# A change to a kernel

A Trainium2 kernel in Tile. Each change is traced through the code before it is run; then its result is given, and at the end why.

## The inputs

From the reference program:

~~~python
kernel_name = 'mk_adaln_ffn_d1_seqx_r2_fff9f0'
~~~

The reference program's inputs, by name, type and shape:

~~~text
x: float32 [4, 1024, 512]
cond_256: float32 [4, 128]
L0_cond_q_right: float32 [4, 128]
L0_cond_spectral_gate: float32 [1, 1, 1, 128]
L0_ffn_gate_w: float32 [8, 512]
L0_ffn_fc1_w: float32 [8, 2048, 512]
L0_ffn_fc1_b: float32 [8, 1, 2048]
L0_ffn_fc2_w: float32 [8, 2048, 512]
L0_ffn_fc2_b: float32 [8, 1, 512]
~~~

## The kernel

This version passes the check below.

~~~python
from contextlib import ExitStack
import concourse.bass as bass
import concourse.tile as tile
from concourse import mybir
from concourse.masks import make_identity, make_upper_triangular
from concourse._compat import with_exitstack
F32 = mybir.dt.float32
BF16 = mybir.dt.bfloat16
I32 = mybir.dt.int32
AF = mybir.ActivationFunctionType
ALU = mybir.AluOpType
AX = mybir.AxisListType
PSUM = bass.MemoryType.PSUM
P = 128
D = 512
NJ = 4
E = 8
K = 2
H = 2048
N = 4096
NT = N // P
CAP = K * (N // E)
NS = E * CAP // P
HALF = 512
HG = 256
NG = H // HG
NHC = H // P
EPS = 1e-8
SIGN_L = ((1, -1, -1, -1), (1, 1, -1, 1), (1, 1, 1, -1), (1, -1, 1, 1))
SIGN_R = ((1, 1, 1, 1), (-1, 1, -1, 1), (-1, 1, 1, -1), (-1, -1, 1, 1))
@with_exitstack
def kernel_body(
    ctx: ExitStack,
    tc: tile.TileContext,
    x: bass.AP,
    xt: bass.AP,
    quat: bass.AP,
    gw: bass.AP,
    b1: bass.AP,
    w1: bass.AP,
    w2: bass.AP,
    b2: bass.AP,
    out: bass.AP,
):
    nc = tc.nc
    V = nc.vector
    const = ctx.enter_context(tc.tile_pool(name="const", bufs=1))
    wpool = ctx.enter_context(tc.tile_pool(name="wpool", bufs=10))
    dram = ctx.enter_context(tc.tile_pool(name="dram", bufs=1, space=bass.MemoryType.DRAM))
    choice = dram.tile([N, 4], F32, name="choice")
    q_sb = const.tile([P, 9], F32, name="q_sb")
    gw_sb = const.tile([P, NJ, E], F32, name="gw_sb")
    b1_sb = const.tile([P, E, NHC], F32, name="b1_sb")
    nc.scalar.dma_start(q_sb, quat)
    nc.scalar.dma_start(gw_sb, gw)
    nc.scalar.dma_start(b1_sb, b1)
    ident = const.tile([P, P], F32, name="ident")
    make_identity(nc, ident)
    M = const.tile([P, NJ, NJ], F32, name="M")
    slot_tok = const.tile([P, NS], I32, name="slot_tok")
    slot_add = const.tile([P, NS], I32, name="slot_add")
    def load_w1(e):
        tiles = []
        for g in range(NG):
            t = wpool.tile([P, NJ, HG], F32, tag="w1", name=f"w1_{e}_{g}")
            nc.sync.dma_start(t, w1[e, g])
            tiles.append(t)
        return tiles
    def load_w2(e):
        tiles = []
        for g in range(NG):
            t = wpool.tile([P, 2, D], F32, tag="w2", name=f"w2_{e}_{g}")
            nc.sync.dma_start(
                t, w2[e, g * HG : (g + 1) * HG, :].rearrange("(c p) d -> p c d", p=P)
            )
            tiles.append(t)
        return tiles
    with ExitStack() as rctx:
        rp = rctx.enter_context(tc.tile_pool(name="rp", bufs=1))
        xp = rctx.enter_context(tc.tile_pool(name="xp", bufs=3))
        oh = rctx.enter_context(tc.tile_pool(name="oh", bufs=2))
        rps = rctx.enter_context(tc.tile_pool(name="rps", bufs=1, space=PSUM))
        upper = rp.tile([P, P], BF16, name="upper")
        make_upper_triangular(nc, upper, 1.0, diag=False)
        ones = rp.tile([P, P], BF16, name="ones")
        nc.gpsimd.memset(ones, 1.0)
        def iota(shape, pattern, base, mult, name):
            i = rp.tile(shape, I32, name=name + "_i")
            nc.gpsimd.iota(i, pattern=pattern, base=base, channel_multiplier=mult)
            f = rp.tile(shape, F32, name=name)
            V.tensor_copy(f, i)
            return f
        lane = iota([P, P], [[1, P]], 0, 0, "lane")
        part = iota([P, 1], [[1, 1]], 0, 1, "part")
        rev = iota([P, E], [[-1, E]], E, 0, "rev")
        blk0 = iota([P, E], [[CAP // P, E]], 0, 0, "blk0")
        tno = iota([P, K, NT], [[0, K], [1, NT]], 0, 0, "tno")
        place = iota([P, CAP // P], [[P, CAP // P]], 0, 1, "place")
        qs = q_sb[:, 0:8].rearrange("p (s c) -> p s c", s=2)
        sq = rp.tile([P, 2, NJ], F32, name="sq")
        V.tensor_tensor(sq, qs, qs, ALU.mult)
        ss = rp.tile([P, 2], F32, name="ss")
        V.tensor_reduce(ss, sq, AX.X, ALU.add)
        V.tensor_scalar(ss, ss, EPS, None, ALU.add)
        rt = rp.tile([P, 2], F32, name="rt")
        nc.scalar.activation(rt, ss, AF.Sqrt)
        rr = rp.tile([P, 2], F32, name="rr")
        V.reciprocal(rr, rt)
        rt2 = rp.tile([P, 2], F32, name="rt2")
        V.tensor_tensor(rt2, ss, rr, ALU.mult)
        V.tensor_tensor(rt2, rt2, rt, ALU.add)
        V.tensor_scalar(rt2, rt2, 0.5, None, ALU.mult)
        V.reciprocal(rr, rt2)
        qn = rp.tile([P, 2, NJ], F32, name="qn")
        V.tensor_tensor(qn, qs, rr.unsqueeze(2).to_broadcast([P, 2, NJ]), ALU.mult)
        L = rp.tile([P, NJ, NJ], F32, name="L")
        R = rp.tile([P, NJ, NJ], F32, name="R")
        for i in range(NJ):
            for k in range(NJ):
                c = i ^ k
                V.tensor_scalar(
                    L[:, i, k : k + 1], qn[:, 0, c : c + 1], float(SIGN_L[i][k]), None, ALU.mult
                )
                V.tensor_scalar(
                    R[:, i, k : k + 1],
                    qn[:, 1, c : c + 1],
                    q_sb[:, 8:9],
                    float(SIGN_R[i][k]),
                    ALU.mult,
                    ALU.mult,
                )
        for k in range(NJ):
            left = L[:, :, k : k + 1].to_broadcast([P, NJ, NJ])
            right = R[:, k : k + 1, :].to_broadcast([P, NJ, NJ])
            if k == 0:
                V.tensor_tensor(M, left, right, ALU.mult)
            else:
                t = rp.tile([P, NJ, NJ], F32, tag="mt", name=f"mt{k}")
                V.tensor_tensor(t, left, right, ALU.mult)
                V.tensor_tensor(M, M, t, ALU.add)
        G = rp.tile([P, NJ, E], F32, name="G")
        for i in range(NJ):
            left = M[:, i, :].unsqueeze(2).to_broadcast([P, NJ, E])
            right = gw_sb[:, i : i + 1, :].to_broadcast([P, NJ, E])
            if i == 0:
                V.tensor_tensor(G, left, right, ALU.mult)
            else:
                t = rp.tile([P, NJ, E], F32, tag="gt", name=f"gt{i}")
                V.tensor_tensor(t, left, right, ALU.mult)
                V.tensor_tensor(G, G, t, ALU.add)
        lg_ps = rps.tile([P, NT, E], F32, name="lg_ps")
        per = 512 // P
        for b in range(N // 512):
            xb = xp.tile([P, NJ, 512], F32, tag="xb", name=f"xb{b}")
            nc.sync.dma_start(xb, xt[b])
            for tt in range(per):
                for j in range(NJ):
                    nc.tensor.matmul(
                        lg_ps[:, b * per + tt, :],
                        lhsT=xb[:, j, tt * P : (tt + 1) * P],
                        rhs=G[:, j, :],
                        start=(j == 0),
                        stop=(j == NJ - 1),
                    )
        w1_t = load_w1(0)
        w2_t = load_w2(0)
        nc.sync.dma_start(out, x)
        TE = [P, NT, E]
        def over_e(a):
            return a.unsqueeze(2).to_broadcast(TE)
        mx = rp.tile([P, NT], F32, name="mx")
        V.tensor_reduce(mx, lg_ps, AX.X, ALU.max)
        sc = rp.tile(TE, F32, name="sc")
        V.tensor_tensor(sc, lg_ps, over_e(mx), ALU.subtract)
        nc.scalar.activation(sc, sc, AF.Exp)
        sm = rp.tile([P, NT], F32, name="sm")
        V.tensor_reduce(sm, sc, AX.X, ALU.add)
        V.reciprocal(sm, sm)
        V.tensor_tensor(sc, sc, over_e(sm), ALU.mult)
        mask = rp.tile([P, K, NT, E], BF16, name="mask")
        picked = rp.tile([P, NT, 4], F32, name="picked")
        top = rp.tile([P, K, NT], F32, name="top")
        revb = rev.unsqueeze(1).to_broadcast(TE)
        for j in range(K):
            V.tensor_reduce(top[:, j, :], sc, AX.X, ALU.max)
            eq = rp.tile(TE, F32, tag="eq", name=f"eq{j}")
            V.tensor_tensor(eq, sc, over_e(top[:, j, :]), ALU.is_equal)
            V.tensor_tensor(eq, eq, revb, ALU.mult)
            first = rp.tile([P, NT], F32, tag="first", name=f"first{j}")
            V.tensor_reduce(first, eq, AX.X, ALU.max)
            V.tensor_tensor(mask[:, j], revb, over_e(first), ALU.is_equal)
            nc.gpsimd.tensor_copy(picked[:, :, 2 + j], first)
            if j == 0:
                V.scalar_tensor_tensor(
                    sc.rearrange("p t e -> p (t e)"),
                    mask[:, j].rearrange("p t e -> p (t e)"),
                    -2.0,
                    sc.rearrange("p t e -> p (t e)"),
                    ALU.mult,
                    ALU.add,
                )
        den = rp.tile([P, NT], F32, name="den")
        V.tensor_tensor(den, top[:, 0, :], top[:, 1, :], ALU.add)
        V.reciprocal(den, den)
        for j in range(K):
            nc.gpsimd.tensor_tensor(picked[:, :, j], top[:, j, :], den, ALU.mult)
        nc.gpsimd.dma_start(choice.rearrange("(t p) c -> p t c", p=P), picked)
        KT = K * NT
        mask_f = mask.rearrange("p k t e -> p (k t e)")
        pre_ps = rps.tile([P, KT, E], F32, name="pre_ps")
        tot_ps = rps.tile([P, KT, E], F32, name="tot_ps")
        nc.tensor.matmul(
            tot_ps.rearrange("p n e -> p (n e)"), lhsT=ones, rhs=mask_f, start=True, stop=True
        )
        nc.tensor.matmul(
            pre_ps.rearrange("p n e -> p (n e)"), lhsT=upper, rhs=mask_f, start=True, stop=True
        )
        cum = rp.tile([P, KT, E], F32, tag="cum", bufs=2, name="cum0")
        V.memset(cum[:, 0:1, :], 0.0)
        V.tensor_copy(cum[:, 1:, :], tot_ps[:, : KT - 1, :])
        s = 1
        while s < KT:
            nxt = rp.tile([P, KT, E], F32, tag="cum", bufs=2, name=f"cum{s}")
            V.tensor_copy(nxt[:, :s, :], cum[:, :s, :])
            V.tensor_tensor(nxt[:, s:, :], cum[:, s:, :], cum[:, : KT - s, :], ALU.add)
            cum = nxt
            s *= 2
        count = rp.tile([P, E], F32, name="count")
        V.tensor_tensor(count, cum[:, KT - 1, :], tot_ps[:, KT - 1, :], ALU.add)
        rank = rp.tile([P, KT, E], F32, name="rank")
        V.tensor_tensor(rank, cum, pre_ps, ALU.add)
        mask_n = mask.rearrange("p k t e -> p (k t) e")
        V.tensor_tensor(rank, rank, mask_n, ALU.mult)
        loc = rp.tile([P, KT], F32, name="loc")
        V.tensor_reduce(loc, rank, AX.X, ALU.add)
        V.tensor_tensor(
            rank, mask_n, blk0.unsqueeze(1).to_broadcast([P, KT, E]), ALU.mult
        )
        hi = rp.tile([P, KT], F32, name="hi")
        V.tensor_reduce(hi, rank, AX.X, ALU.add)
        valid = rp.tile([P, KT], F32, name="valid")
        V.tensor_scalar(valid, loc, float(CAP), None, ALU.is_lt)
        loc_i = rp.tile([P, KT], I32, name="loc_i")
        V.tensor_copy(loc_i, loc)
        V.tensor_scalar(loc_i, loc_i, P - 1, None, ALU.bitwise_and)
        lo = rp.tile([P, KT], F32, name="lo")
        V.tensor_copy(lo, loc_i)
        up = rp.tile([P, KT], F32, name="up")
        V.tensor_tensor(up, loc, lo, ALU.subtract)
        V.scalar_tensor_tensor(hi, up, 1.0 / P, hi, ALU.mult, ALU.add)
        V.tensor_scalar(up, valid, -1000.0, 1000.0, ALU.mult, ALU.add)
        V.tensor_tensor(hi, hi, up, ALU.add)
        tok_ps = rps.tile([P, 2, NS], F32, name="tok_ps")
        CH = 16
        tno_f = tno.rearrange("p k t -> p (k t)")
        for c in range(KT // CH):
            cs = slice(c * CH, (c + 1) * CH)
            A = oh.tile([P, CH, P], BF16, tag="A", name=f"A{c}")
            V.tensor_tensor(
                A,
                lane.unsqueeze(1).to_broadcast([P, CH, P]),
                lo[:, cs].unsqueeze(2).to_broadcast([P, CH, P]),
                ALU.is_equal,
            )
            B = oh.tile([P, CH, NS], BF16, tag="B", name=f"B{c}")
            V.tensor_tensor(
                B,
                lane[:, :NS].unsqueeze(1).to_broadcast([P, CH, NS]),
                hi[:, cs].unsqueeze(2).to_broadcast([P, CH, NS]),
                ALU.is_equal,
            )
            W = oh.tile([P, CH, 2, NS], BF16, tag="W", name=f"W{c}")
            V.tensor_scalar(W[:, :, 0, :], B, part, None, ALU.mult)
            V.tensor_tensor(
                W[:, :, 1, :],
                B,
                tno_f[:, cs].unsqueeze(2).to_broadcast([P, CH, NS]),
                ALU.mult,
            )
            for i in range(CH):
                n = c * CH + i
                nc.tensor.matmul(
                    tok_ps.rearrange("p a s -> p (a s)"),
                    lhsT=A[:, i, :],
                    rhs=W[:, i].rearrange("p a s -> p (a s)"),
                    start=(n == 0),
                    stop=(n == KT - 1),
                )
        tok = rp.tile([P, 2, NS], F32, name="tok")
        V.tensor_copy(tok, tok_ps)
        tokf = rp.tile([P, NS], F32, name="tokf")
        V.scalar_tensor_tensor(tokf, tok[:, 1, :], float(P), tok[:, 0, :], ALU.mult, ALU.add)
        V.tensor_scalar(tokf, tokf, float(N - 1), None, ALU.min)
        V.tensor_copy(slot_tok, tokf)
        SE = [P, E, CAP // P]
        empty = rp.tile(SE, F32, name="empty")
        V.tensor_tensor(
            empty,
            place.unsqueeze(1).to_broadcast(SE),
            count.unsqueeze(2).to_broadcast(SE),
            ALU.is_ge,
        )
        use = rp.tile([P, NS], F32, name="use")
        V.scalar_tensor_tensor(
            use, empty.rearrange("p e s -> p (e s)"), float(N), tokf, ALU.mult, ALU.add
        )
        V.tensor_copy(slot_add, use)
    hp = ctx.enter_context(tc.tile_pool(name="hp", bufs=18))
    xdp = ctx.enter_context(tc.tile_pool(name="xdp", bufs=2))
    xgp = ctx.enter_context(tc.tile_pool(name="xgp", bufs=8))
    op = ctx.enter_context(tc.tile_pool(name="op", bufs=3))
    sp = ctx.enter_context(tc.tile_pool(name="sp", bufs=3))
    ps_x = ctx.enter_context(tc.tile_pool(name="ps_x", bufs=1, space=PSUM))
    ps_h = ctx.enter_context(tc.tile_pool(name="ps_h", bufs=2, space=PSUM))
    ps_o = ctx.enter_context(tc.tile_pool(name="ps_o", bufs=2, space=PSUM))
    NH = E * CAP // HALF
    PER = HALF // P
    def gather(n, src, tag):
        tiles = []
        for st in range(PER):
            t = xgp.tile([P, D], F32, tag=tag, name=f"{tag}_{n}_{st}")
            s = n * PER + st
            nc.gpsimd.indirect_dma_start(
                out=t,
                out_offset=None,
                in_=src,
                in_offset=bass.IndirectOffsetOnAxis(ap=slot_tok[:, s : s + 1], axis=0),
            )
            tiles.append(t)
        return tiles
    def weights(n):
        e = n // (CAP // HALF)
        c = sp.tile([P, PER, 4], F32, tag="c", name=f"c_{n}")
        for st in range(PER):
            s = n * PER + st
            nc.gpsimd.indirect_dma_start(
                out=c[:, st, :],
                out_offset=None,
                in_=choice,
                in_offset=bass.IndirectOffsetOnAxis(ap=slot_tok[:, s : s + 1], axis=0),
            )
        mine = sp.tile([P, PER, K], F32, tag="mine", name=f"mine_{n}")
        V.tensor_scalar(mine, c[:, :, K:], float(E - e), None, ALU.is_equal)
        V.tensor_tensor(mine, mine, c[:, :, :K], ALU.mult)
        w = sp.tile([P, PER], F32, tag="w", name=f"w_{n}")
        V.tensor_reduce(w, mine, AX.X, ALU.add)
        return w
    def rotate(n, xg):
        xps = []
        for j in range(NJ):
            t = ps_x.tile([P, HALF], F32, tag=f"xps{j}", name=f"xps_{n}_{j}")
            for st in range(PER):
                nc.tensor.transpose(
                    t[:, st * P : (st + 1) * P], xg[st][:, j * P : (j + 1) * P], ident
                )
            xps.append(t)
        xd = xdp.tile([P, NJ, HALF], F32, tag="xd", name=f"xd_{n}")
        for i in range(NJ):
            nc.scalar.activation(xd[:, i, :], xps[0], AF.Copy, scale=M[:, i, 0:1])
        for j in range(1, NJ):
            for i in range(NJ):
                V.scalar_tensor_tensor(
                    xd[:, i, :], xps[j], M[:, i, j : j + 1], xd[:, i, :], ALU.mult, ALU.add
                )
        return xd
    xg_cur = gather(0, x, "xg")
    xg_next = gather(1, x, "xg")
    xd = rotate(0, xg_cur)
    b2_sb = None
    for n in range(NH):
        e, half = divmod(n, CAP // HALF)
        if half == 0:
            b2_sb = op.tile([P, D], F32, tag="b2", bufs=2, name=f"b2_{e}")
            nc.gpsimd.dma_start(b2_sb, b2[e : e + 1, :].to_broadcast([P, D]))
        last = half == CAP // HALF - 1
        hT = []
        for hc in range(NHC):
            ph = ps_h.tile([P, HALF], F32, tag="ph", name=f"ph_{n}_{hc}")
            g, o = divmod(hc * P, HG)
            for c in range(NJ):
                nc.tensor.matmul(
                    ph,
                    lhsT=w1_t[g][:, c, o : o + P],
                    rhs=xd[:, c, :],
                    start=(c == 0),
                    stop=(c == NJ - 1),
                )
            h = hp.tile([P, HALF], F32, tag="h", name=f"h_{n}_{hc}")
            nc.scalar.activation(h, ph, AF.Relu, bias=b1_sb[:, e, hc : hc + 1])
            hT.append(h)
        if last and e + 1 < E:
            w1_t = load_w1(e + 1)
        if n + 1 < NH:
            xg_cur, xg_next = xg_next, (gather(n + 2, x, "xg") if n + 2 < NH else None)
            xd = rotate(n + 1, xg_cur)
        wgt = weights(n)
        xo = gather(n, out, "xo")
        for st in range(PER):
            po = ps_o.tile([P, D], F32, tag="po", name=f"po_{n}_{st}")
            for hc in range(NHC):
                nc.tensor.matmul(
                    po,
                    lhsT=hT[hc][:, st * P : (st + 1) * P],
                    rhs=w2_t[hc // 2][:, hc % 2, :],
                    start=(hc == 0),
                    stop=(hc == NHC - 1),
                )
            o_sb = op.tile([P, D], F32, tag="o", name=f"o_{n}_{st}")
            V.tensor_tensor(o_sb, po, b2_sb, ALU.add)
            V.scalar_tensor_tensor(o_sb, o_sb, wgt[:, st : st + 1], xo[st], ALU.mult, ALU.add)
            s = n * PER + st
            nc.gpsimd.indirect_dma_start(
                out=out,
                out_offset=bass.IndirectOffsetOnAxis(ap=slot_add[:, s : s + 1], axis=0),
                in_=o_sb,
                in_offset=None,
                bounds_check=N - 1,
                oob_is_err=False,
            )
        if last and e + 1 < E:
            w2_t = load_w2(e + 1)
def kernel(**inputs):
    import numpy as np
    import concourse.bacc as bacc
    from concourse.bass_utils import run_bass_kernel_spmd
    a = {k: np.asarray(v) for k, v in inputs.items()}
    x = np.ascontiguousarray(a["x"]).reshape(N, D)
    quat = np.concatenate(
        [
            a["cond_256"].T,
            a["L0_cond_q_right"].T,
            a["L0_cond_spectral_gate"].reshape(1, P).T,
        ],
        axis=1,
    )
    laid = {
        "x": x,
        "xt": x.reshape(N // 512, 512, NJ, P).transpose(0, 3, 2, 1),
        "quat": quat,
        "gw": a["L0_ffn_gate_w"].reshape(E, NJ, P).transpose(2, 1, 0),
        "b1": a["L0_ffn_fc1_b"].reshape(E, NHC, P).transpose(2, 0, 1),
        "w1": a["L0_ffn_fc1_w"].reshape(E, NG, HG, NJ, P).transpose(0, 1, 4, 3, 2),
        "w2": a["L0_ffn_fc2_w"],
        "b2": a["L0_ffn_fc2_b"].reshape(E, D),
    }
    nc = bacc.Bacc("TRN2", target_bir_lowering=False, num_devices=1)
    arrays, args = {}, []
    for name, v in laid.items():
        v = np.ascontiguousarray(v)
        arrays[f"in_{name}_dram"] = v
        args.append(
            nc.dram_tensor(
                f"in_{name}_dram", v.shape, mybir.dt.from_np(v.dtype), kind="ExternalInput"
            ).ap()
        )
    args.append(nc.dram_tensor("out_0_dram", (N, D), F32, kind="ExternalOutput").ap())
    with tile.TileContext(nc) as tc:
        kernel_body(tc, *args)
    r = run_bass_kernel_spmd(nc, [arrays], core_ids=[0])
    return r.results[0]["out_0_dram"].reshape(4, 1024, D)
~~~

## The check

Each version is built for the chip and then run in the instruction-level simulator with its race detector on. The run must end, and the outputs must be finite and agree with the reference within bounds. A version can fail by a data race, a semaphore race, a deadlock, NaN or inf, wrong values, a read of memory that it has not written, or a refusal by the build. The simulator fills memory that was never written with NaN and refuses most reads of bytes that still belong to an earlier tile. Tile gives a tile its slot at its first write; tiles of one tag take their slots in the order in which the code first writes them, while other ready work may be reordered; a deadlock over slots is found when the kernel is built. The race detector takes semaphore waits and drains, with what follows from them, as order. Queue order serves between TensorE's matmuls and transposes, except in the row-tile case below; on another engine it does not order a compute instruction's write after an earlier compute instruction's read, whatever the distance. It also counts as data races, when nothing orders them, two engines on one PSUM bank and 32-partition quadrant, reads included; two matmuls from different row tiles of one tiling mode into one bank and quadrant; and two Pool instructions in which different Q7 cores both read or both write the same 16 partitions, the cores being counted from each operand's start partition. A wait on an engine's compute instruction covers its earlier compute instructions. Most reads of SBUF or PSUM bytes last written under another tensor's name are refused, padding included.

## Change 1, to the kernel above

~~~diff
--- before.py
+++ after.py
@@ -22,9 +22,12 @@
 CAP = K * (N // E)
 NS = E * CAP // P
 HALF = 512
-HG = 256
-NG = H // HG
+PER = HALF // P
+NG = 4
+HG = H // NG
+HB = HG // 2
 NHC = H // P
+DB = D // 2
 EPS = 1e-8
 SIGN_L = ((1, -1, -1, -1), (1, 1, -1, 1), (1, 1, 1, -1), (1, -1, 1, 1))
 SIGN_R = ((1, 1, 1, 1), (-1, 1, -1, 1), (-1, 1, 1, -1), (-1, -1, 1, 1))
@@ -45,7 +48,8 @@
     nc = tc.nc
     V = nc.vector
     const = ctx.enter_context(tc.tile_pool(name="const", bufs=1))
-    wpool = ctx.enter_context(tc.tile_pool(name="wpool", bufs=10))
+    wpool = ctx.enter_context(tc.tile_pool(name="wpool", bufs=2))
+    wsum = ctx.enter_context(tc.tile_pool(name="wsum", bufs=1))
     dram = ctx.enter_context(tc.tile_pool(name="dram", bufs=1, space=bass.MemoryType.DRAM))
     choice = dram.tile([N, 4], F32, name="choice")
     q_sb = const.tile([P, 9], F32, name="q_sb")
@@ -59,22 +63,49 @@
     M = const.tile([P, NJ, NJ], F32, name="M")
     slot_tok = const.tile([P, NS], I32, name="slot_tok")
     slot_add = const.tile([P, NS], I32, name="slot_add")
-    def load_w1(e):
-        tiles = []
-        for g in range(NG):
-            t = wpool.tile([P, NJ, HG], F32, tag="w1", name=f"w1_{e}_{g}")
-            nc.sync.dma_start(t, w1[e, g])
-            tiles.append(t)
-        return tiles
-    def load_w2(e):
-        tiles = []
-        for g in range(NG):
-            t = wpool.tile([P, 2, D], F32, tag="w2", name=f"w2_{e}_{g}")
-            nc.sync.dma_start(
-                t, w2[e, g * HG : (g + 1) * HG, :].rearrange("(c p) d -> p c d", p=P)
-            )
-            tiles.append(t)
-        return tiles
+    def load_w1(k):
+        e, g = divmod(k, NG)
+        w = wpool.tile([P, 2, 2, 2, HB], F32, tag="w1", name=f"w1_{k}")
+        nc.sync.dma_start(w, w1[e, g])
+        return w
+    def load_w2(k):
+        e, g = divmod(k, NG)
+        w = wpool.tile([P, 2, 2, D], F32, tag="w2", name=f"w2_{k}")
+        nc.sync.dma_start(
+            w, w2[e, g * HG : (g + 1) * HG, :].rearrange("(a c p) d -> p a c d", p=P, c=2)
+        )
+        return w
+    def sums(pool, tag, k, shape, b11, b12, b21, b22):
+        t = [pool.tile(shape, F32, tag=f"{tag}{i}", name=f"{tag}{i}_{k}") for i in range(4)]
+        G = nc.gpsimd
+        steps = [
+            lambda: G.tensor_tensor(t[0], b12, b11, ALU.subtract),
+            lambda: G.tensor_tensor(t[1], b22, t[0], ALU.subtract),
+            lambda: G.tensor_tensor(t[2], b22, b12, ALU.subtract),
+            lambda: G.tensor_tensor(t[3], b21, t[1], ALU.subtract),
+        ]
+        return [b11, b21, b22, t[3], t[0], t[1], t[2]], steps
+    def left1(k, w):
+        s = [wsum.tile([P, 2, HB], F32, tag=f"s{i}", name=f"s{i}_{k}") for i in range(4)]
+        G = nc.gpsimd
+        steps = [
+            lambda: G.tensor_tensor(s[0], w[:, 1, 0], w[:, 1, 1], ALU.add),
+            lambda: G.tensor_tensor(s[1], s[0], w[:, 0, 0], ALU.subtract),
+            lambda: G.tensor_tensor(s[2], w[:, 0, 0], w[:, 1, 0], ALU.subtract),
+            lambda: G.tensor_tensor(s[3], w[:, 0, 1], s[1], ALU.subtract),
+        ]
+        return [w[:, 0, 0], w[:, 0, 1], s[3], w[:, 1, 1], s[0], s[1], s[2]], steps
+    def right2(k, w):
+        return sums(
+            wsum,
+            "t",
+            k,
+            [P, 2, DB],
+            w[:, 0, :, :DB],
+            w[:, 0, :, DB:],
+            w[:, 1, :, :DB],
+            w[:, 1, :, DB:],
+        )
     with ExitStack() as rctx:
         rp = rctx.enter_context(tc.tile_pool(name="rp", bufs=1))
         xp = rctx.enter_context(tc.tile_pool(name="xp", bufs=3))
@@ -162,8 +193,11 @@
                         start=(j == 0),
                         stop=(j == NJ - 1),
                     )
-        w1_t = load_w1(0)
-        w2_t = load_w2(0)
+        w1_next, w2_next = load_w1(0), load_w2(0)
+        left_next, steps = left1(0, w1_next)
+        right_next, more = right2(0, w2_next)
+        for f in [*steps, *more]:
+            f()
         nc.sync.dma_start(out, x)
         TE = [P, NT, E]
         def over_e(a):
@@ -305,120 +339,322 @@
             use, empty.rearrange("p e s -> p (e s)"), float(N), tokf, ALU.mult, ALU.add
         )
         V.tensor_copy(slot_add, use)
-    hp = ctx.enter_context(tc.tile_pool(name="hp", bufs=18))
+    hp = ctx.enter_context(tc.tile_pool(name="hp", bufs=2))
+    up = ctx.enter_context(tc.tile_pool(name="up", bufs=2))
+    rp2 = ctx.enter_context(tc.tile_pool(name="rp2", bufs=1))
+    vp = ctx.enter_context(tc.tile_pool(name="vp", bufs=3))
     xdp = ctx.enter_context(tc.tile_pool(name="xdp", bufs=2))
-    xgp = ctx.enter_context(tc.tile_pool(name="xgp", bufs=8))
-    op = ctx.enter_context(tc.tile_pool(name="op", bufs=3))
-    sp = ctx.enter_context(tc.tile_pool(name="sp", bufs=3))
+    xtp = ctx.enter_context(tc.tile_pool(name="xtp", bufs=1))
+    xgp = ctx.enter_context(tc.tile_pool(name="xgp", bufs=4))
+    op = ctx.enter_context(tc.tile_pool(name="op", bufs=2))
+    ap = ctx.enter_context(tc.tile_pool(name="ap", bufs=1))
+    sp = ctx.enter_context(tc.tile_pool(name="sp", bufs=2))
     ps_x = ctx.enter_context(tc.tile_pool(name="ps_x", bufs=1, space=PSUM))
-    ps_h = ctx.enter_context(tc.tile_pool(name="ps_h", bufs=2, space=PSUM))
-    ps_o = ctx.enter_context(tc.tile_pool(name="ps_o", bufs=2, space=PSUM))
-    NH = E * CAP // HALF
-    PER = HALF // P
-    def gather(n, src, tag):
-        tiles = []
-        for st in range(PER):
-            t = xgp.tile([P, D], F32, tag=tag, name=f"{tag}_{n}_{st}")
-            s = n * PER + st
+    ps_1 = ctx.enter_context(tc.tile_pool(name="ps_1", bufs=2, space=PSUM))
+    ps_2 = ctx.enter_context(tc.tile_pool(name="ps_2", bufs=3, space=PSUM))
+    SLOTS = CAP // P
+    NK = E * NG
+    LAG = 2
+    def gather(e, tiles, src, tag):
+        out_tiles = []
+        for st in tiles:
+            t = xgp.tile([P, D], F32, tag=tag, name=f"{tag}_{e}_{st}")
+            s = e * SLOTS + st
             nc.gpsimd.indirect_dma_start(
                 out=t,
                 out_offset=None,
                 in_=src,
                 in_offset=bass.IndirectOffsetOnAxis(ap=slot_tok[:, s : s + 1], axis=0),
             )
-            tiles.append(t)
-        return tiles
-    def weights(n):
-        e = n // (CAP // HALF)
-        c = sp.tile([P, PER, 4], F32, tag="c", name=f"c_{n}")
-        for st in range(PER):
-            s = n * PER + st
+            out_tiles.append(t)
+        return out_tiles
+    def weights(e):
+        c = sp.tile([P, SLOTS, 4], F32, tag="c", name=f"c_{e}")
+        for st in range(SLOTS):
+            s = e * SLOTS + st
             nc.gpsimd.indirect_dma_start(
                 out=c[:, st, :],
                 out_offset=None,
                 in_=choice,
                 in_offset=bass.IndirectOffsetOnAxis(ap=slot_tok[:, s : s + 1], axis=0),
             )
-        mine = sp.tile([P, PER, K], F32, tag="mine", name=f"mine_{n}")
+        mine = sp.tile([P, SLOTS, K], F32, tag="mine", name=f"mine_{e}")
         V.tensor_scalar(mine, c[:, :, K:], float(E - e), None, ALU.is_equal)
         V.tensor_tensor(mine, mine, c[:, :, :K], ALU.mult)
-        w = sp.tile([P, PER], F32, tag="w", name=f"w_{n}")
+        w = sp.tile([P, SLOTS], F32, tag="w", name=f"w_{e}")
         V.tensor_reduce(w, mine, AX.X, ALU.add)
         return w
-    def rotate(n, xg):
-        xps = []
-        for j in range(NJ):
-            t = ps_x.tile([P, HALF], F32, tag=f"xps{j}", name=f"xps_{n}_{j}")
+    class Slots:
+        def __init__(self, e):
+            self.e = e
+            self.a = xdp.tile([P, NJ, HALF], F32, tag="xa", name=f"xa_{e}")
+            self.c = xtp.tile([P, 2, HALF], F32, tag="xc", name=f"xc_{e}")
+            self.b = xdp.tile([P, 2, HALF], F32, tag="xb", name=f"xb_{e}")
+            self.xg = {}
+        def gather(self, half):
+            self.xg[half] = gather(
+                self.e, range(half * PER, (half + 1) * PER), x, "xg"
+            )
+        def of(self, half, i):
+            return self.a[:, i] if half == 0 else (self.c[:, i] if i < 2 else self.b[:, i - 2])
+        def transposed(self, half, j, pool, tag):
+            t = pool.tile([P, HALF], F32, tag=tag, name=f"xps_{self.e}_{half}_{j}")
             for st in range(PER):
                 nc.tensor.transpose(
-                    t[:, st * P : (st + 1) * P], xg[st][:, j * P : (j + 1) * P], ident
+                    t[:, st * P : (st + 1) * P],
+                    self.xg[half][st][:, j * P : (j + 1) * P],
+                    ident,
                 )
-            xps.append(t)
-        xd = xdp.tile([P, NJ, HALF], F32, tag="xd", name=f"xd_{n}")
-        for i in range(NJ):
-            nc.scalar.activation(xd[:, i, :], xps[0], AF.Copy, scale=M[:, i, 0:1])
-        for j in range(1, NJ):
+            return t
+        def add(self, half, i, j, t):
+            to = self.of(half, i)
+            if j == 0:
+                nc.scalar.activation(to, t, AF.Copy, scale=M[:, i, 0:1])
+            else:
+                V.scalar_tensor_tensor(to, t, M[:, i, j : j + 1], to, ALU.mult, ALU.add)
+        def factors(self):
+            return sums(
+                xtp,
+                "x",
+                self.e,
+                [P, 2, HALF],
+                self.a[:, :2],
+                self.c,
+                self.a[:, 2:],
+                self.b,
+            )
+    background = []
+    def turn():
+        if background:
+            background.pop(0)()
+    def product1(out, m, factors, n, first):
+        for c in range(2):
+            nc.tensor.matmul(
+                out[:, m],
+                lhsT=factors[0][n][:, c, m * P : (m + 1) * P],
+                rhs=factors[1][n][:, c, :],
+                start=first and c == 0,
+                stop=c == 1,
+                skip_group_check=True,
+            )
+    def product2(out, st0, factors, n, first):
+        for m in range(2):
+            for c in range(2):
+                nc.tensor.matmul(
+                    out[:, m],
+                    lhsT=factors[0][n][:, c, (st0 + m) * P : (st0 + m + 1) * P],
+                    rhs=factors[1][n][:, c, :],
+                    start=first and m == 0 and c == 0,
+                    stop=c == 1,
+                    skip_group_check=True,
+                )
+    hidden = {}
+    def layer1(k, factors):
+        e, g = divmod(k, NG)
+        lo, hi = (b1_sb[:, e, g * 4 + 2 * a : g * 4 + 2 * a + 2] for a in range(2))
+        a = ps_1.tile([P, 2, HALF], F32, tag="p1", name=f"a1_{k}")
+        b = ps_1.tile([P, 2, HALF], F32, tag="p1", name=f"b1_{k}")
+        def new(pool, tag, name=None):
+            return pool.tile([P, 2, HALF], F32, tag=tag, name=f"{name or tag}_{k}")
+        def biased(to, m, bias, func=AF.Identity):
+            nc.scalar.activation(to[:, m], a[:, m], func, bias=bias[:, m : m + 1])
+        h11, h21, h22 = (new(hp, t) for t in ("h11", "h21", "h22"))
+        s1, s2, s3, s4 = (new(hp, t) for t in ("hs1", "hs2", "hs3", "hs4"))
+        hidden[k] = [h11, h21, s4, h22, s1, s2, s3]
+        u1 = new(up, "u", "u1")
+        for m in range(2):
+            product1(a, m, factors, 0, True)
+            biased(u1, m, lo)
+            yield
+        for m in range(2):
+            product1(b, m, factors, 1, True)
+            if m == 1:
+                V.tensor_tensor(h11, b, u1, ALU.add)
+                nc.scalar.activation(h11, h11, AF.Relu)
+            yield
+        u2 = new(up, "u", "u2")
+        for m in range(2):
+            product1(a, m, factors, 5, False)
+            biased(u2, m, lo)
+            yield
+        for m in range(2):
+            product1(b, m, factors, 4, True)
+            yield
+        u3 = new(up, "u", "u3")
+        for m in range(2):
+            product1(a, m, factors, 6, False)
+            biased(u3, m, hi)
+            if m == 1:
+                V.tensor_tensor(h22, b, u3, ALU.add)
+                nc.scalar.activation(h22, h22, AF.Relu)
+            yield
+        for m in range(2):
+            product1(a, m, factors, 3, False)
+            biased(h21, m, hi, AF.Relu)
+            yield
+        r12 = new(rp2, "r12")
+        for m in range(2):
+            product1(b, m, factors, 2, False)
+            if m == 1:
+                V.tensor_tensor(r12, b, u2, ALU.add)
+                background[:0] = [
+                    lambda: V.scalar_tensor_tensor(s1, r12, 0.0, h22, ALU.max, ALU.add),
+                    lambda: V.tensor_tensor(s2, s1, h11, ALU.subtract),
+                    lambda: V.scalar_tensor_tensor(s3, r12, 0.0, h11, ALU.max, ALU.subtract),
+                    lambda: V.tensor_tensor(s4, h21, s2, ALU.subtract),
+                ]
+            yield
+    def first_layers():
+        xs = Slots(0)
+        xs.gather(0)
+        for j in range(NJ):
+            t = xs.transposed(0, j, ps_2, "p2")
             for i in range(NJ):
-                V.scalar_tensor_tensor(
-                    xd[:, i, :], xps[j], M[:, i, j : j + 1], xd[:, i, :], ALU.mult, ALU.add
-                )
-        return xd
-    xg_cur = gather(0, x, "xg")
-    xg_next = gather(1, x, "xg")
-    xd = rotate(0, xg_cur)
-    b2_sb = None
-    for n in range(NH):
-        e, half = divmod(n, CAP // HALF)
-        if half == 0:
-            b2_sb = op.tile([P, D], F32, tag="b2", bufs=2, name=f"b2_{e}")
-            nc.gpsimd.dma_start(b2_sb, b2[e : e + 1, :].to_broadcast([P, D]))
-        last = half == CAP // HALF - 1
-        hT = []
-        for hc in range(NHC):
-            ph = ps_h.tile([P, HALF], F32, tag="ph", name=f"ph_{n}_{hc}")
-            g, o = divmod(hc * P, HG)
-            for c in range(NJ):
-                nc.tensor.matmul(
-                    ph,
-                    lhsT=w1_t[g][:, c, o : o + P],
-                    rhs=xd[:, c, :],
-                    start=(c == 0),
-                    stop=(c == NJ - 1),
-                )
-            h = hp.tile([P, HALF], F32, tag="h", name=f"h_{n}_{hc}")
-            nc.scalar.activation(h, ph, AF.Relu, bias=b1_sb[:, e, hc : hc + 1])
-            hT.append(h)
-        if last and e + 1 < E:
-            w1_t = load_w1(e + 1)
-        if n + 1 < NH:
-            xg_cur, xg_next = xg_next, (gather(n + 2, x, "xg") if n + 2 < NH else None)
-            xd = rotate(n + 1, xg_cur)
-        wgt = weights(n)
-        xo = gather(n, out, "xo")
-        for st in range(PER):
-            po = ps_o.tile([P, D], F32, tag="po", name=f"po_{n}_{st}")
-            for hc in range(NHC):
-                nc.tensor.matmul(
-                    po,
-                    lhsT=hT[hc][:, st * P : (st + 1) * P],
-                    rhs=w2_t[hc // 2][:, hc % 2, :],
-                    start=(hc == 0),
-                    stop=(hc == NHC - 1),
-                )
-            o_sb = op.tile([P, D], F32, tag="o", name=f"o_{n}_{st}")
-            V.tensor_tensor(o_sb, po, b2_sb, ALU.add)
-            V.scalar_tensor_tensor(o_sb, o_sb, wgt[:, st : st + 1], xo[st], ALU.mult, ALU.add)
-            s = n * PER + st
-            nc.gpsimd.indirect_dma_start(
-                out=out,
-                out_offset=bass.IndirectOffsetOnAxis(ap=slot_add[:, s : s + 1], axis=0),
-                in_=o_sb,
-                in_offset=None,
-                bounds_check=N - 1,
-                oob_is_err=False,
-            )
-        if last and e + 1 < E:
-            w2_t = load_w2(e + 1)
+                xs.add(0, i, j, t)
+        xs.gather(1)
+        xf, fill = xs.factors()
+        left_f, w1_t, w2_t = left_next, None, None
+        nxt = None
+        for k in range(NK):
+            e, g = divmod(k, NG)
+            if k + 1 < NK:
+                w1_t, w2_t = load_w1(k + 1), load_w2(k + 1)
+                left_n, steps = left1(k + 1, w1_t)
+                loaded[k + 1] = w2_t
+            else:
+                left_n, steps = None, []
+            if g == 0 and e + 1 < E:
+                nxt = Slots(e + 1)
+            if g == NG - 1 and e + 1 < E:
+                xf_n, fill_n = nxt.factors()
+                steps = [f for pair in zip(steps, fill_n) for f in pair]
+                per = 2
+            else:
+                per = 1
+            for i, _ in enumerate(layer1(k, (left_f, xf))):
+                if k == 0 and i in (0, 1, 2, 3):
+                    t = xs.transposed(1, i, ps_2, "p2")
+                    for c in range(NJ):
+                        xs.add(1, c, i, t)
+                    if i == 3:
+                        for f in fill:
+                            f()
+                if e + 1 < E and g < 2 and k > 0 or k == 0 and i > 5:
+                    half = g
+                    if i == (6 if k == 0 else 0):
+                        nxt.gather(half)
+                    if i in (6, 8, 10, 12):
+                        j = (i - 6) // 2
+                        t = nxt.transposed(half, j, ps_x, "xps")
+                        if j == 0:
+                            for c in range(NJ):
+                                nxt.add(half, c, j, t)
+                        else:
+                            background.extend(
+                                lambda n=nxt, c=c, j=j, t=t, half=half: n.add(half, c, j, t)
+                                for c in range(NJ)
+                            )
+                if i in (7, 8, 9, 13):
+                    for f in steps[:per]:
+                        f()
+                    steps = steps[per:]
+                yield
+            left_f = left_n
+            if g == NG - 1 and e + 1 < E:
+                xf = xf_n
+    loaded = {}
+    rights = {0: right_next}
+    def second_layers():
+        state = {}
+        def start(k, st0):
+            e, g = divmod(k, NG)
+            if g == 0 and st0 == 0:
+                state["acc"] = ap.tile([P, SLOTS, D], F32, tag="acc", name=f"acc_{e}")
+                b2_sb = op.tile([P, D], F32, tag="b2", bufs=1, name=f"b2_{e}")
+                nc.gpsimd.dma_start(b2_sb, b2[e : e + 1, :].to_broadcast([P, D]))
+                state["before"] = b2_sb.unsqueeze(1).to_broadcast([P, SLOTS, D])
+            if g == 1 and st0 == 0:
+                state["before"] = state["acc"]
+            a = ps_2.tile([P, 2, DB], F32, tag="p2", name=f"a2_{k}_{st0}")
+            v1 = vp.tile([P, 2, DB], F32, tag="v", name=f"v1_{k}_{st0}")
+            product2(a, st0, (hidden[k], rights[k]), 0, True)
+            V.tensor_tensor(v1, a, state["before"][:, st0 : st0 + 2, :DB], ALU.add)
+            return a, v1
+        units = [(k, st0) for k in range(NK) for st0 in range(0, PER, 2)]
+        a, v1 = start(0, 0)
+        yield
+        for n, (k, st0) in enumerate(units):
+            e, g = divmod(k, NG)
+            acc, before = state["acc"], state["before"]
+            factors = (hidden[k], rights[k])
+            top, low = slice(st0, st0 + 2), slice(PER + st0, PER + st0 + 2)
+            o11, o12 = acc[:, top, :DB], acc[:, top, DB:]
+            o21, o22 = acc[:, low, :DB], acc[:, low, DB:]
+            i12, i21, i22 = before[:, top, DB:], before[:, low, :DB], before[:, low, DB:]
+            b = ps_2.tile([P, 2, DB], F32, tag="p2", name=f"b2_{k}_{st0}")
+            product2(b, st0, factors, 1, True)
+            V.tensor_tensor(o11, b, v1, ALU.add)
+            yield
+            v2 = vp.tile([P, 2, DB], F32, tag="v", name=f"v2_{k}_{st0}")
+            product2(a, st0, factors, 5, False)
+            V.tensor_tensor(v2, a, i12, ALU.add)
+            yield
+            product2(b, st0, factors, 4, True)
+            yield
+            v3 = vp.tile([P, 2, DB], F32, tag="v", name=f"v3_{k}_{st0}")
+            product2(a, st0, factors, 6, False)
+            V.tensor_tensor(v3, a, i22, ALU.add)
+            V.tensor_tensor(o22, b, v3, ALU.add)
+            yield
+            last_of_group = st0 + 2 == PER
+            if last_of_group and k + 1 < NK:
+                rights[k + 1], more = right2(k + 1, loaded[k + 1])
+                for f in more[:3]:
+                    f()
+            if n + 1 < len(units):
+                ahead = start(*units[n + 1])
+                yield
+            product2(a, st0, factors, 3, False)
+            V.tensor_tensor(o21, a, i21, ALU.add)
+            yield
+            product2(b, st0, factors, 2, False)
+            V.tensor_tensor(o12, b, v2, ALU.add)
+            if last_of_group and k + 1 < NK:
+                more[3]()
+            if g == NG - 1:
+                if st0 == 0:
+                    state["w"] = weights(e)
+                tiles = (st0, st0 + 1, PER + st0, PER + st0 + 1)
+                rows = gather(e, tiles, out, "xo")
+                for st, xo in zip(tiles, rows):
+                    s = e * SLOTS + st
+                    o_sb = op.tile([P, D], F32, tag="o", name=f"o_{e}_{st}")
+                    V.scalar_tensor_tensor(
+                        o_sb, acc[:, st, :], state["w"][:, st : st + 1], xo, ALU.mult, ALU.add
+                    )
+                    nc.gpsimd.indirect_dma_start(
+                        out=out,
+                        out_offset=bass.IndirectOffsetOnAxis(ap=slot_add[:, s : s + 1], axis=0),
+                        in_=o_sb,
+                        in_offset=None,
+                        bounds_check=N - 1,
+                        oob_is_err=False,
+                    )
+            yield
+            if n + 1 < len(units):
+                a, v1 = ahead
+    with tc.manual_schedule():
+        first, second = first_layers(), second_layers()
+        for _ in range(14 + LAG):
+            next(first)
+            turn()
+        going = True
+        while going:
+            going = False
+            for gen in (first, second):
+                if next(gen, "end") != "end":
+                    going = True
+                turn()
 def kernel(**inputs):
     import numpy as np
     import concourse.bacc as bacc
@@ -439,7 +675,7 @@
         "quat": quat,
         "gw": a["L0_ffn_gate_w"].reshape(E, NJ, P).transpose(2, 1, 0),
         "b1": a["L0_ffn_fc1_b"].reshape(E, NHC, P).transpose(2, 0, 1),
-        "w1": a["L0_ffn_fc1_w"].reshape(E, NG, HG, NJ, P).transpose(0, 1, 4, 3, 2),
+        "w1": a["L0_ffn_fc1_w"].reshape(E, NG, 2, HB, 2, 2, P).transpose(0, 1, 6, 2, 4, 5, 3),
         "w2": a["L0_ffn_fc2_w"],
         "b2": a["L0_ffn_fc2_b"].reshape(E, D),
     }
~~~

### Trace

**Step 1. Hunks.**
- Constants: `NG = 4`, HG 512, HB 256, DB 256.
- Pools: `wpool` bufs 2, new `wsum` bufs 1.
- Loaders: one w1 and one w2 tile per k; `sums`, `left1` and `right2` build Winograd operands on Pool, with tags s0-3 and t0-3.
- Prologue of the routing block: loads and operand sums for k=0.
- Main pools: hp, up, rp2, vp, xdp, xtp, xgp, op, ap, sp; PSUM `ps_x` 1, `ps_1` 2, `ps_2` 3.
- `Slots`, `background`/`turn`, `product1/2`, `layer1`, `first_layers`, `second_layers`, and the driver under `tc.manual_schedule()`.
- Host: w1 layout.

**Step 2. Is there space?** PSUM: xps 1 bank; p1 is [P,2,512] F32, 2 banks x 2 = 4; p2 1 bank x 3 = 3. The total is 8.
SBUF per partition in KiB: wpool 32, wsum 16, hp 7x4x2 = 56, up 8, rp2 4, vp 6, xdp 24, xtp 20, xgp 16, op 6, ap 16. That sums to 204 KiB = 208896 B. const with 32-byte padding adds 64+128+512+512+64+256+256 = 1792, and sp adds 256+128+64 = 448. The total is 211136 against about 212,800. It fits by about 1,700 B.

**Step 3. Host layout.** `reshape(E, NG, 2, HB, 2, 2, P).transpose(0,1,6,2,4,5,3)` gives [e,g,p,a,K-half,c,HB], which matches the tile `[P,2,2,2,HB]`. `w[:, 0, 1]` is row half 0, K half 1, with c inside. Closed.

**Step 4. Operands and accumulation.** The Pool sums read SBUF only: w, `self.a/b/c`. In `product1`, each `out[:, m]` is its own bank, so start on c==0 clears that bank alone. In `product2` both m share one bank; start only at m=0,c=0 clears the bits, and the m=1 columns then overwrite. This is the idiom the Trainium skill's PSUM page gives for two groups in one bank. V reads of `a` between products are mid-group reads, which that page allows when synchronised; each V add takes only one PSUM input.

**Step 5. Step numbering.** `layer1` yields 14 times, so first-step s is k=s//14, i=s%14. `second` yields once, then 7 per unit (6 in the last), with two units per k. The driver does `for _ in range(14 + LAG)`: 16 first-steps, each followed by one `turn()`. After that each round is a first-step, a turn, a second-step and a turn.

**Step 6. Are s1..s4 of hidden written before use?** They go to the front of `background` at step 14k+13. For k=0 the turns at steps 13, 14, 15 and 16 issue them. Index 5 is first read at second-step 2 (after first-step 18). In steady state four turns end before second-step 14k-1. Closed.

**Step 7. Weight rings.** `left1(k+1)` writes s0 at i=7, after the product of factor 4 (i=6,7); s1 at i=8 after factor 5 (i=4,5); s2 at i=9 after factor 6 (i=8,9); s3 at i=13 after factor 2. `right2` writes t0-t2 after factors 5, 4 and 6, and t3 after factor 2. `load_w2(2)` at step 14 needs the slot of w2_0, which second-steps 0..14 read later in the text. Does this lock? Only the sync queue waits. Behind it is `load_w1(3)`, traced at step 28 and needed by Pool at step 35. The last read of w2_0 is second-step 14, after first-step 30. Those reads need nothing behind the blocked DMA, so engine by engine this one resolves.

**Step 8. h, p2 and acc rings.** h11 of k is written at step 14k+3, and h11 of k-2 is last read by first-step 14k-7. p2 tiles go a0, b0, a1, b1; b1 takes a0's slot after `o21` has read a0. The new acc is first written in the unit after the last `o_sb`. These close.

**Step 9. xps ring, steady state.** `transposed(half, j, ps_x, "xps")` runs at i=6, 8, 10, 12 with bufs=1. For j>=1 four adds are queued, to be issued one per turn. In steady state two turns per step give four turns between i=8 and i=10, just enough, and the same from 10 to 12. The adds of j=3 finish in the next k, well before i=6.

**Step 10. xps ring, k=0.** Does the same count hold in the start-up loop? The condition `k == 0 and i > 5` makes these transposes run there, with one turn per step.
- Step 8: j=1 transposed, queue [1c0..1c3]; the turn issues 1c0.
- Step 9: turn 1c1.
- Step 10: j=2 is transposed into the only xps slot while 1c2 and 1c3 are still unissued. Turn 1c2.
- Step 11: turn 1c3. No other V instruction lies between, so PE can wait here and still proceed.
- Step 12: PE has `product1(b, 0, ..., 2)`, then the transposes of j=3, which need the j=2 tile released. Its four readers 2c0..2c3 are all unissued. Turn 2c0.
- Step 13: PE `product1(b, 1, ..., 2)`; V `V.tensor_tensor(r12, b, u2, ALU.add)`; then `background[:0] = [...]` puts s1..s4 ahead of 2c1. Turn s1.
- Steps 14, 15, 16: s2, s3, s4. Only the turn after second-step 0 issues 2c1.

**Step 11. Is this a cycle or just a delay?** The PE transposes of xps j=3 wait for the release of xps j=2, that is for V's 2c3. On V, 2c3 stands behind `r12`. `r12` reads b with m=1, produced by a PE matmul standing behind those transposes. The Trainium skill states that VectorE is strict FIFO and that MATMULs start and complete in program order. With traced order kept in each engine, the ring is PE transpose -> V 2c3 -> V r12 -> PE product -> PE transpose. No second slot exists: `ps_x` has `bufs=1`. It happens in the first expert, on constants, so every run meets it.

**Step 12. Could reordering break it?** 2c1..2c3 have no data dependence on r12, so a scheduler free to move them up would escape. The block is inside `tc.manual_schedule()`, whose body is not printed. Its name and the exact hand counts of steps 7 and 9 indicate that code order is kept.

**Step 13. Remaining places.** xg: gather(0) of `nxt` at step 6 follows the transposes at i=0..3. gather(1) at step 14 follows the transposes at step 12. xc of `nxt` is written at g=1, after the last `fill` read of the old one. `b2_` at bufs=1 is reloaded only after its g==0 readers. No other fault appears.

**Step 14. Weighing.** The algebra, space and legality show no fault. The finding is the start-up loop's single turn per step against a one-buffer xps tag that needs four adds retired between transposes. The forecast is a slot deadlock found at build. The remaining doubt is whether manual scheduling keeps V's traced order.

Verdict before the run: it deadlocks (chance of passing: 24 in 100).

### Result

The version deadlocked.

~~~text
DeadlockException: Deadlock detected!
Tile s3_1_674 (needed by I-820, InstTensorTensor from kernel.py::95) is waiting for a slot of tag 's3' of pool 'wsum' (bufs=1); all of that tag's slots are held by s3_0_347.
Tile xps_1_0_3_811 (needed by I-812, InstMatmult from kernel.py::403) is waiting for a slot of tag 'xps' of pool 'ps_x' (bufs=1); all of that tag's slots are held by xps_1_0_2_798.
Tile w2_2_824 (needed by I-825, InstDMACopy from kernel.py::74) is waiting for a slot of tag 'w2' of pool 'wpool' (bufs=2); all of that tag's slots are held by w2_0_342, w2_1_669.
If the tiles on a line above must be live at the same time, raise bufs= for their tag or give some of them another tag.
  line 693, in kernel: with tile.TileContext(nc) as tc:
~~~

## Trying a fix

Steps 10 and 11 found this. `xps_1_0_3_811` is the j=3 transpose of step 12, held off by `xps_1_0_2_798`. Pool's `s3_1_674` waits on PE's factor-2 products reading `s3_0_347`; `w2_2_824` waits on second-layer reads of `w2_0_342`. Both follow from that ring.

~~~diff
--- before.py
+++ after.py
@@ -649,4 +649,5 @@
             next(first)
             turn()
+            turn()
         going = True
         while going:
~~~

Two turns per start-up step issue 1c0..1c3 at steps 8 and 9 and 2c0..2c3 at steps 10 and 11, all before j=3 at step 12 and `r12` at step 13. Then s1..s4 go out at steps 13 and 14, the last two adds at step 15, so nothing is left over at step 16. No tile or byte is added. The w2 ring should clear by step 7. Wrong values or a race hidden by the build failure remain possible. Chance of passing: 83 in 100.

The patched version gave wrong values.

~~~text
output 0 (4, 1024, 512): relative error 1.777e-01 (under 2e-2 is asked for); farthest at (3, 999, 367): -0.3126756548881531 for 0.7989248037338257
~~~

### A second try, on top of the first

The first fault is gone: the build passes and the run ends. A second one, which the deadlock hid, now shows as relative error 1.777e-01. In layer two the operands are A11 = h11 and A21 = relu(r12). Operand 6 should be A11 - A21, yet `V.scalar_tensor_tensor(s3, r12, 0.0, h11, ALU.max, ALU.subtract)` gives A21 - A11. Its partner `t[2]` is b22 - b12, so product 6 comes out negated in `v3` and in `a`, and reaches `o22` and `o21`. Layer one is consistent, since `left1` takes A11 - A21. One convention is needed on both sides. Keeping the fused `s3` line, `sums` must give b12 - b22; it also serves layer one, so `s[2]` must become A21 - A11. Layer one's product is unchanged, layer two's sign is corrected.

~~~diff
--- before.py
+++ after.py
@@ -82,5 +82,5 @@
             lambda: G.tensor_tensor(t[0], b12, b11, ALU.subtract),
             lambda: G.tensor_tensor(t[1], b22, t[0], ALU.subtract),
-            lambda: G.tensor_tensor(t[2], b22, b12, ALU.subtract),
+            lambda: G.tensor_tensor(t[2], b12, b22, ALU.subtract),
             lambda: G.tensor_tensor(t[3], b21, t[1], ALU.subtract),
         ]
@@ -92,5 +92,5 @@
             lambda: G.tensor_tensor(s[0], w[:, 1, 0], w[:, 1, 1], ALU.add),
             lambda: G.tensor_tensor(s[1], s[0], w[:, 0, 0], ALU.subtract),
-            lambda: G.tensor_tensor(s[2], w[:, 0, 0], w[:, 1, 0], ALU.subtract),
+            lambda: G.tensor_tensor(s[2], w[:, 1, 0], w[:, 0, 0], ALU.subtract),
             lambda: G.tensor_tensor(s[3], w[:, 0, 1], s[1], ALU.subtract),
         ]
~~~

Recounting all seven products of both layers with the swapped differences gives the four blocks: P1+P2, P1+P6+P5+P3, P1+P6+P7+P4 and P1+P6+P7+P5. Only operand order changes, so tiles, slots, space and instruction order stay as in the version that ran. Biases, row halves, accumulator slices and step order also check out. The remaining risk is a further wrong value that the sign error masked; fp32 rounding of the sums should stay far below 2e-2. Chance of passing: 93 in 100.

The patched version passed the check.

The run confirms that the build orders and the values fall within bounds (not run on a chip). The extra `turn()` cures the ring, as the run of the first try already showed; the two swapped differences cure the sign and were tested only together. The `V.` adds are only issued earlier, no wait is added and the change is kept. Steady state still counts exactly four turns between claims, so anything added to that queue would need a fresh count.

## Why change 1 failed

The deciding rule comes from the message and the code: with `bufs=1` and order kept inside `tc.manual_schedule()`, every reader of the held tile must stand, on its own engine, ahead of anything that waits on work behind the next claim. A reader written after the claim is harmless where nothing of that kind precedes it, as 1c2 and 1c3 were in step 10. The body of `tc.manual_schedule()` is not printed, but the deadlock and its cure by one more `turn()` fit it. In the kernel before the change, `rotate` wrote all adds of a tile directly after all its transposes, with no queue between.

The second rule is algebra: a factored product that is added with an unchanged sign keeps its value only if both operand differences are taken as the scheme has them or both are reversed. `sums` serves both layers, so its sign has to suit `left1` and the fused `s3` line alike. Before the change each matmul of the two layers used plain weights and plain activations, so no such pair existed.

On a chip. The build stops while the instructions are being ordered, so no program exists and nothing reaches a chip.

The trace in hindsight. Steps 10 and 11 decided it, and their counts recompute.

Step 14, "The algebra, space and legality show no fault", is false on algebra. Layer 2 builds `s3` as relu(`r12`) minus `h11`, the negative of the form `left1` used, against the same b22 - b12. The first try's run, which ended with wrong values, and the passing patched version bear this out. Step 13, "No other fault appears", fails likewise. Step 4 followed the accumulation but not the signs.

Step 12 rested on the unprinted `tc.manual_schedule()` and hand counts. The results support kept order.

To carry over. When queued closures release the tiles of a small ring under a fixed order, count the turns between successive claims separately for start-up, include anything inserted at the queue's front, and see what stands ahead of each late reader on its engine. When a factored product is reused, check both operands' signs.
